# A change to a kernel

A Trainium2 kernel in raw Bass for eight cores. Each change is traced through the code before it is run; then its result is given, and at the end why.

## The inputs

From the reference program:

~~~python
kernel_name = 'mk_seq_postln_d1_jaxref_2048_4cf0e2'
def setup_inputs(seed: int = 0):
    np.random.seed(seed)
    _w = jnp.asarray
    def _L0_attn_setup():
        import jax, jax.numpy as jnp
        import numpy as np
        DIM = 2048
        H = 16
        KV = 4
        D = DIM // H
        G = H // KV
        ROPE_MAX = 2048
        def _rope_cache():
            inv_freq = 1.0 / 10000.0 ** (jnp.arange(0, D, 2, dtype=jnp.float32) / D)
            t = jnp.arange(ROPE_MAX, dtype=jnp.float32)
            freqs = jnp.einsum('i,j->ij', t, inv_freq)
            emb = jnp.concatenate([freqs, freqs], axis=-1)
            return (jnp.cos(emb)[None, None], jnp.sin(emb)[None, None])
        def _rotate_half(x):
            x1, x2 = jnp.split(x, 2, axis=-1)
            return jnp.concatenate([-x2, x1], axis=-1)
        key = jax.random.key(seed)
        ks = jax.random.split(key, 9)
        s = 0.02
        return {'x': jax.random.normal(ks[0], (2, 2048, DIM), dtype=jnp.float32), 'wq': jax.random.normal(ks[1], (DIM, DIM), dtype=jnp.float32) * s, 'bq': jax.random.normal(ks[2], (DIM,), dtype=jnp.float32) * s, 'wk': jax.random.normal(ks[3], (D * KV, DIM), dtype=jnp.float32) * s, 'bk': jax.random.normal(ks[4], (D * KV,), dtype=jnp.float32) * s, 'wv': jax.random.normal(ks[5], (D * KV, DIM), dtype=jnp.float32) * s, 'bv': jax.random.normal(ks[6], (D * KV,), dtype=jnp.float32) * s, 'wo': jax.random.normal(ks[7], (DIM, DIM), dtype=jnp.float32) * s, 'bo': jax.random.normal(ks[8], (DIM,), dtype=jnp.float32) * s}
    _L0_attn_in = _L0_attn_setup()
    def _L0_ffn_setup():
        import jax, jax.numpy as jnp
        import numpy as np
        QMAX = 127.0
        EPS = 1e-08
        def _quant_dequant(v, axis):
            scale = jnp.max(jnp.abs(v), axis=axis, keepdims=True) / QMAX
            scale = jnp.maximum(scale, EPS)
            q = jnp.clip(jnp.round(v / scale), -QMAX, QMAX)
            return q * scale
        def _ste(v, axis):
            return v + jax.lax.stop_gradient(_quant_dequant(v, axis) - v)
        key = jax.random.key(seed)
        k1, k2, k3 = jax.random.split(key, 3)
        H, I = (2048, 5632)
        x = jax.random.normal(k1, (4, 2048, H), dtype=jnp.float32)
        w_gate_up = jax.random.normal(k2, (2 * I, H), dtype=jnp.float32) * H ** (-0.5)
        w_down = jax.random.normal(k3, (H, I), dtype=jnp.float32) * I ** (-0.5)
        return {'x': x, 'w_gate_up': w_gate_up, 'w_down': w_down}
    _L0_ffn_in = _L0_ffn_setup()
    _d = {
        "L0_attn_x": _L0_attn_in["x"],
        "L0_attn_wq": _L0_attn_in["wq"],
        "L0_attn_bq": _L0_attn_in["bq"],
        "L0_attn_wk": _L0_attn_in["wk"],
        "L0_attn_bk": _L0_attn_in["bk"],
        "L0_attn_wv": _L0_attn_in["wv"],
        "L0_attn_bv": _L0_attn_in["bv"],
        "L0_attn_wo": _L0_attn_in["wo"],
        "L0_attn_bo": _L0_attn_in["bo"],
        "L0_ffn_w_gate_up": _L0_ffn_in["w_gate_up"],
        "L0_ffn_w_down": _L0_ffn_in["w_down"],
    }
    _x0 = _d["L0_attn_x"]
    _d["L0_attn_x"] = jax.random.normal(jax.random.fold_in(jax.random.key(seed), 1), (4, 4096, 2048), dtype=_x0.dtype)
    del _x0
    return _d
~~~

## The kernel

This version passes the check below. Parts that the changes do not touch are left out, as marked.

~~~python
import contextlib
import numpy as np
import ml_dtypes
import concourse.bass as bass
import concourse.mybir as mybir
from concourse.bass_utils import run_bass_kernel_spmd
F32 = mybir.dt.float32
BF16 = mybir.dt.bfloat16
F16 = mybir.dt.float16
I32 = mybir.dt.int32
AF = mybir.ActivationFunctionType
ALU = mybir.AluOpType
AX = mybir.AxisListType
# ... lines 14 to 16 left out
        self.S, self.C, self.I, self.H, self.KV, self.TG = (4096, 2048, 5632,
                                                            16, 4, 1024)
        self.T = self.S // 2
        self.D = 128
        self.NC = self.C // 128
# ... lines 22 to 24 left out
        self.NI = self.I // 128
        self.NT = self.T // 128
        self.G = self.H // self.KV
        self.NOB = self.C // 512
def host_consts(cfg):
    D, H, G, TG = cfg.D, cfg.H, cfg.G, cfg.TG
# ... lines 31 to 42 left out
    u = np.arange(TG)[None, :]
    p = np.arange(128)[:, None]
# ... lines 45 to 52 stand in the diff
    for g in range(NG):
# ... lines 54 to 59 left out
class Mem:
    def __init__(self, nc, es, cfg):
        self.nc, self.es = nc, es
        S, T, C, I, H, KV, HD, TG = (cfg.S, cfg.T, cfg.C, cfg.I, cfg.H,
                                     cfg.KV, cfg.D, cfg.TG)
        NC, NS, NG, NI, NT = cfg.NC, cfg.NS, cfg.NG, cfg.NI, cfg.NT
        KVD = KV * HD
        def dram(name, shape, dtp=F32, kind="ExternalInput"):
            return nc.dram_tensor(name, shape, dtp, kind=kind).ap()
        self.xb_d = dram("xb", [8, 4, 128, 2048])
        self.xown_d = dram("x_own", [T, C])
        self.wq_d = dram("wqb", [H, 128, 2048])
# ... lines 72 to 78 stand in the diff
        self.bv_d = dram("bv_r", [1, KVD])
        self.bo_d = dram("bo_r", [1, C])
        self.beta_d = dram("beta", [128, NG * NS])
# ... lines 82 to 88 stand in the diff
        self.x2_d = dram("x2_d", [T, C], BF16, "Internal")
        self.h_d = dram("h_d", [NT, 128, I], F32, "Internal")
        self.w2T_d = dram("w2T_d", [NC, 128, I], BF16, "Internal")
        self.rrow_d = dram("rrow_d", [2, 8, 128], F32, "Internal")
        BASE = 16512
        R2 = 65536
        CO = 131072
        R3 = CO + 4960
        def at(name, off, cols, dtp):
            return nc.alloc_sbuf_tensor_at(name, [128, cols], dtp,
                                           offset=BASE + off)
        co = [CO]
        def const(name, cols, dtp=F32, size=4):
            t = at(name, co[0], cols, dtp)
            co[0] += (cols * size + 31) // 32 * 32
            assert co[0] <= R3
            return t
# ... lines 106 to 112 stand in the diff
        self.esel = const("esel", 64, BF16, 2)
        self.bk = const("bk_s", KV)
# ... lines 115 to 123 left out
        self.qsc = const("qsc", 16)
        self.c1536 = const("c1536", 1)
# ... lines 126 to 133 left out
        self.banks = [self.pS[0][:, 0:512], self.pS[0][:, 512:1024],
                      self.pS[1][:, 0:512], self.pS[1][:, 512:1024],
                      self.pV[:, 0:512], self.pV[:, 512:1024]]
        self.pMh = [self.pM[:, 0:512], self.pM[:, 512:1024]]
# ... lines 138 to 162 left out
        self.xqT = at("xqT", R2, NC * T, BF16)
# ... lines 164 to 167 left out
                    at("ati1", R3 + 53248, 2048, BF16)]
# ... lines 169 to 180 stand in the diff
                    at("wT11", R3 + 36864, C, BF16)]]
        self.rowb = at("rowb", R3 + 20480, T, F32)
        self.hmax = at("hmax", R3 + 40960, T, F32)
        self.w2Ts = at("w2Ts", R3 + 49152, I, BF16)
        self.sg = [at(f"sgl{i}", R3 + 60416 + i * 2048, 512, F32)
                   for i in range(2)]
        self.hab = [at(f"hab{i}", R3 + 64512 + i * 2048, 512, F32)
# ... lines 188 to 205 stand in the diff
        self.slab = [at("slab0", 0, HW * 4, BF16),
# ... lines 207 to 221 left out
    def sem(self, name):
        return self.es.enter_context(self.nc.semaphore(name))
    def sems(self, name, n):
        return [self.sem(f"{name}{i}") for i in range(n)]
# ... lines 226 to 234 left out
def _program(nc, es, cfg, m):
    T, C, I, H, KV = cfg.T, cfg.C, cfg.I, cfg.H, cfg.KV
    NC, NS, NG, NMIX, NI, NT, NOB, G4 = (cfg.NC, cfg.NS, cfg.NG, cfg.NMIX,
                                         cfg.NI, cfg.NT, cfg.NOB, cfg.G)
    TG, S = cfg.TG, cfg.S
    KVD = KV * cfg.D
    NH = NG * H
    NK = NH * NS
    LAG = 3
    NST = 4 * NI
    L = NI - 1
# ... lines 246 to 249 left out
    banks, pMh = m.banks, m.pMh
# ... lines 251 to 263 left out
    w2s0 = [(NST - 24) * b // NC + 4 for b in range(NC)]
# ... lines 265 to 271 stand in the diff
            for j in range(4)]
# ... lines 273 to 275 left out
    def rbuf(r):
        return 0 if r == 1 else r % 4
    def qbuf(r):
        return 0 if r == 1 else r % 2
    def rbuf_before(r):
# ... lines 281 to 286 stand in the diff
        if level == len(levels):
            levels.append(None)
# ... lines 289 to 323 left out
    tile_done = {p: step_of[p, 3] + 1 for p in range(NI)}
    ld_st = m.sems("ld_st", 3)
    ld_const = m.sem("ld_const")
    ld_tab = m.sem("ld_tab")
    ld_wq = m.sems("ld_wq", 2)
    st_rr = m.sems("st_rr", 2)
    ld_rcp = m.sem("ld_rcp")
    st_at = m.sems("st_at", 2)
    cast_wo = m.sem("cast_wo")
    ld_wo = m.sem("ld_wo")
    ld_at = m.sems("ld_at", 2)
    ld_bo = m.sem("ld_bo")
    ld_xt = m.sems("ld_xt", 2)
    st_x2 = m.sem("st_x2")
# ... lines 338 to 343 stand in the diff
    ld_x2 = m.sems("ld_x2", 6)
    st_out = m.sems("st_out", 4)
# ... lines 346 to 351 left out
    p_s = m.sem("p_s")
# ... lines 353 to 364 stand in the diff
    a_wkv = m.sem("a_wkv")
    a_k = m.sem("a_k")
    a_exp = m.sem("a_exp")
# ... lines 368 to 375 stand in the diff
    a_abs = m.sem("a_abs")
# ... lines 377 to 394 left out
    v_pv = m.sem("v_pv")
# ... lines 396 to 400 left out
    v_yn = m.sem("v_yn")
# ... lines 402 to 418 stand in the diff
    v_hs = m.sem("v_hs")
# ... lines 420 to 436 left out
    def sync(e):
# ... lines 438 to 453 left out
        for cc in range(4):
# ... lines 455 to 462 left out
        for cc in range(4):
            stage("v", 0, cc, m.wv_d[cc])
        for cc in range(4):
            load_x(1, cc)
# ... lines 467 to 473 stand in the diff
        def inverse_sums(n):
            r8 = m.rr[0:8, (n % 2) * 128:(n % 2 + 1) * 128]
            row = m.rrow_d[n % 2]
# ... lines 477 to 479 left out
            e.dma_start(out=row, in_=r8).then_inc(st_rr[n % 2], 16)
# ... lines 481 to 516 left out
        def load_xt(tt):
            if tt >= 2:
                e.wait_ge(a_x2, tt - 1)
# ... lines 520 to 522 left out
        def load_w1(r):
            if r >= 2 * NI:
                return
            before = rbuf_before(r)
# ... lines 527 to 534 stand in the diff
            if b:
                e.wait_ge(a_w2q, b)
# ... lines 537 to 541 left out
        for tt in range(NT):
            if tt + 2 < NT:
                e.wait_ge(p_wo, 4 * (tt + 1))
                load_at(tt + 2)
            if tt == NT - 1:
                e.wait_ge(p_wo, 4 * NT)
# ... lines 548 to 553 stand in the diff
            if tt + 2 < NT:
# ... lines 555 to 559 left out
            if tt == 6:
                e.wait_ge(v_at, NH)
# ... lines 562 to 567 stand in the diff
            e.dma_start(out=m.h_d[k * 4:k * 4 + 4, :, p * 128:(p + 1) * 128]
                        .rearrange("q p t -> p q t"),
                        in_=m.hst[s % 4][:].rearrange("p (q t) -> p q t",
                                                      t=128)).then_inc(
                            st_h[s % 4], 16)
# ... lines 573 to 582 left out
        def load_h(n):
# ... lines 584 to 591 left out
            e.dma_start(out=m.hraw[n % 2][:],
                        in_=m.h_d[tt][:, hf * HW:(hf + 1) * HW]).then_inc(
                            ld_h[n % 2], 16)
# ... lines 595 to 620 stand in the diff
                load_slab(0)
            if ee == 2:
# ... lines 623 to 628 left out
            if ee == 7:
                e.wait_ge(p_gu, NST)
# ... lines 631 to 653 left out
        for n, (tg, ob, hf) in enumerate(seq):
# ... lines 655 to 680 left out
    def tensor(e):
        free = [None, None]
        def wait_free(i):
            if free[i] is not None:
                e.wait_ge(free[i][0], free[i][1])
# ... lines 686 to 730 left out
        def q_proj(n, i0, i1):
            g = n // H
            for i in range(i0, min(i1, 2 * NC)):
# ... lines 734 to 743 left out
                if c == NC - 1:
                    mm.then_inc(p_q, 1)
                    free[th] = (v_qp, 2 * n + th + 1)
# ... lines 747 to 753 stand in the diff
                     m.qpre[:, th * 512:(th + 1) * 512], start=True,
# ... lines 755 to 763 left out
        for cc in range(4):
            for kv in range(KV):
                k_mm(0, kv, range(cc * 4, cc * 4 + 4))
        for cc in range(4):
# ... lines 768 to 774 left out
        for cc in range(4):
            for kv in range(KV):
                k_mm(1, kv, range(cc * 4, cc * 4 + 4))
        for tt in range(4):
# ... lines 779 to 852 left out
        for k in range(NK):
# ... lines 854 to 873 left out
            if k >= LAG and j != LAG - 1:
# ... lines 875 to 893 stand in the diff
                e.wait_ge(v_xr, k)
            for j in range(4):
# ... lines 896 to 918 stand in the diff
            e.wait_ge(ld_at[tt % 2], 16 * (tt // 2 + 1))
            for ob in range(NOB):
# ... lines 921 to 928 left out
                i.then_inc(p_wo, 1)
                if ob == 0 and tt in (6, 10, 14):
# ... lines 931 to 961 stand in the diff
            for j in range(4):
# ... lines 963 to 967 left out
            free[0] = (v_hs, 5 * g4 + 1)
        def row(job):
# ... lines 970 to 975 stand in the diff
            i.then_inc(p_row, 1)
# ... lines 977 to 1012 stand in the diff
                    if s >= 3:
                        e.wait_ge(v_h, s - 2)
                    elif s == 0:
# ... lines 1016 to 1022 stand in the diff
                                 m.xqT[:, c * T + k * 512:
                                       c * T + (k + 1) * 512],
# ... lines 1025 to 1032 stand in the diff
                free[0] = (v_xr, 4)
# ... lines 1034 to 1037 left out
        for n, (tg, ob, hf) in enumerate(seq):
# ... lines 1039 to 1065 left out
    def vector(e):
# ... lines 1067 to 1154 left out
        for tt in range(4):
# ... lines 1156 to 1216 left out
        def rows_at(n):
# ... lines 1218 to 1221 left out
            e.tensor_tensor(m.ato[n % 2][:], m.pvraw[:], m.rcp[:],
                            ALU.mult).then_inc(v_at, 1)
        n_mask = 0
        for k in range(NK):
            n, j = divmod(k, NS)
            g, kb = n // H, order[n // H][j]
            if g * NMIX <= kb < (g + 1) * NMIX:
                off = (kb - g * NMIX) * 128
# ... lines 1230 to 1236 stand in the diff
            if n:
# ... lines 1238 to 1273 left out
        tree_last(NH - 1)
# ... lines 1275 to 1336 stand in the diff
            if k == 3:
                e.wait_ge(st_x2, 16 * NT)
            e.wait_ge(v_sx, 4 * k + 4)
            if k:
                e.wait_ge(p_xr, k)
                e.wait_ge(v_xr, k)
# ... lines 1343 to 1352 left out
        for tt in range(NT):
            y = m.xt[tt % 2]
            for ob in range(NOB):
                yb = y[:, ob * 512:(ob + 1) * 512]
                e.wait_ge(p_wo, 4 * tt + ob + 1)
                if ob == 0:
                    e.wait_ge(g_xt, tt + 1)
                e.tensor_tensor(yb, banks[ob], yb, ALU.add).then_inc(v_y, 1)
# ... lines 1361 to 1363 left out
                if ob == 0 and tt in (6, 10, 14):
# ... lines 1365 to 1381 stand in the diff
# ... lines 1382 to 1385 left out
            e.tensor_scalar(y[:], y[:], m.lnst[:, 0:1], m.lnst[:, 3:4],
                            ALU.subtract, ALU.mult).then_inc(v_yn, 1)
            e.wait_ge(v_yn, tt + 1)
            e.reduce_max(m.lnw[:, 0:1], y[:], axis=AX.X,
                         apply_absolute_value=True).then_inc(v_ym, 1)
            e.wait_ge(v_ym, tt + 1)
            e.tensor_scalar(m.sx_all[:, tt:tt + 1], m.lnw[:, 0:1],
                            1.0 / 127.0, 1e-8, ALU.mult, ALU.max).then_inc(
                                v_sx, 1)
            e.wait_ge(v_sx, tt + 1)
            if tt >= 2:
                e.wait_ge(a_q16, tt - 1)
# ... lines 1398 to 1401 left out
            if tt == 1:
# ... lines 1403 to 1414 stand in the diff
            e.wait_ge(ld_w2, 16 * (b + 1))
            e.reduce_max(m.qsc[:, 8 + part:9 + part],
                         m.w2raw[:, part * hw:(part + 1) * hw], axis=AX.X,
                         apply_absolute_value=True).then_inc(v_w2s, 1)
# ... lines 1419 to 1424 left out
            e.tensor_scalar(m.s2a[:, b:b + 1], m.qsc[:, 10:11], 1.0 / 127.0,
                            1e-8, ALU.mult, ALU.max).then_inc(v_w2s, 1)
            e.wait_ge(v_w2s, done + 4)
            if b:
# ... lines 1429 to 1443 stand in the diff
            if s >= 4:
                e.wait_ge(st_h[s % 4], 16 * (s // 4))
# ... lines 1446 to 1452 stand in the diff
# ... lines 1453 to 1455 left out
                                   ALU.mult).then_inc(v_h, 1)
        def h_max(s):
            k = steps[s][1]
            row = m.hmax[:, k * 512:(k + 1) * 512]
# ... lines 1460 to 1484 left out
        def quant_h(n):
            if n >= 2 * NT:
                return
            tt, hf = hseq[n]
# ... lines 1489 to 1492 left out
            e.tensor_tensor(hr3, hr3, bcast3(
                m.rowb[:, tt * 128:(tt + 1) * 128], HI2),
# ... lines 1495 to 1504 stand in the diff
                nn = seq.index(((tt - 5) // 4, NOB - 1, hf))
                e.wait_ge(p_y, 4 * nn + (tt - 5) % 4 + 1)
            e.tensor_scalar(m.hq[tt % 5][hf][:], hr[:], MAGIC, MAGIC,
                            ALU.add, ALU.subtract).then_inc(v_hq, 1)
        for s in range(NST):
# ... lines 1510 to 1559 stand in the diff
                inner(s - 1)
# ... lines 1561 to 1574 stand in the diff
                x_row(3, pMh[0])
            e.wait_ge(p_gu, s + 1)
            if s >= 2:
                e.wait_ge(a_silu, s - 1)
            e.tensor_tensor(m.gt[s % 2][:], pGU[s % 3][:, 0:512],
                            m.rowb[:, k * 512:(k + 1) * 512],
                            ALU.mult).then_inc(v_gt, 1)
# ... lines 1582 to 1592 left out
        for n, (tg, ob, hf) in enumerate(seq):
# ... lines 1594 to 1643 left out
    def scalar(e):
# ... lines 1645 to 1649 left out
        for cc in range(4):
            cast_w("k", cc, m.wkb)
        for cc in range(4):
# ... lines 1653 to 1662 left out
        for k in range(NK):
# ... lines 1664 to 1675 left out
            e.activation(m.pring[:, (k % 12) * TG:(k % 12 + 1) * TG],
# ... lines 1677 to 1729 stand in the diff
                             a_q16, 1)
            if tt:
# ... lines 1732 to 1745 stand in the diff
        def inner_abs(s):
# ... lines 1747 to 1749 left out
            e.activation(m.hab[s % 2][:], m.hst[s % 4][:], AF.Abs, bias=0.0,
                         scale=1.0).then_inc(a_abs, 1)
# ... lines 1752 to 1759 left out
        def row(job, dst):
            e.wait_ge(p_row, job + 1)
            e.activation(dst, pMh[1], AF.Identity, bias=0.0,
                         scale=1.0).then_inc(a_row, 1)
# ... lines 1764 to 1766 left out
        def h_row(g4):
            e.wait_ge(v_gt, NST - 7 + 2 * g4 + 1)
            row(h_job[g4], m.rowb[:, g4 * 512:(g4 + 1) * 512])
# ... lines 1770 to 1815 stand in the diff
            if s >= 2:
                e.wait_ge(v_h, s - 1)
            e.activation(m.sg[s % 2][:], m.gt[s % 2][:], AF.Silu, bias=0.0,
                         scale=m.s1a[:, 2 * p:2 * p + 1]).then_inc(a_silu, 1)
            if ee == 2:
                e.wait_ge(a_w16, 2 * NI)
# ... lines 1822 to 1825 left out
        for n, (tg, ob, hf) in enumerate(seq):
# ... lines 1827 to 1889 left out
        for tt in range(NT):
# ... lines 1891 to 1901 left out
def make_in_maps(cfg, x, wq, bq_, wk, bk_, wv, bv_, wo, bo_, w1, w2,
# ... lines 1903 to 1905 left out
    cc = np.ascontiguousarray
# ... lines 1907 to 1910 left out
    shared = dict(
        wqb=cc(f(wq).T.reshape(16, 128, cfg.H, cfg.D).transpose(2, 1, 0, 3)
# ... lines 1913 to 1920 stand in the diff
        **consts)
    in_maps = []
    for c in range(n_cores):
        b, hf = divmod(c, 2)
# ... lines 1925 to 1927 left out
        in_maps.append(dict(shared, xb=cc(xb.reshape(8, 4, 128, 2048)),
                            x_own=cc(x[b, r:r + cfg.T]),
                            beta=host_beta(cfg, hf)))
# ... lines 1931 to 1934 left out
    cfg = Cfg()
# ... lines 1936 to 1947 left out
~~~

## The check

Each version is built for the chip and then run in the instruction-level simulator with its race detector on. The run must end, and the outputs must be finite and agree with the reference within bounds. A version can fail by a data race, a semaphore race, a deadlock, NaN or inf, wrong values, a read of memory that it has not written, or a refusal by the build. The simulator fills memory that was never written with NaN and refuses most reads of bytes that still belong to an earlier tile.

## Change 1, to the kernel above

~~~diff
--- before.py
+++ after.py
@@ -45,8 +45,7 @@
     mask = np.exp((u >= p).astype(np.float64)).astype(BF)
     return dict(rts=np.ascontiguousarray(rts.reshape(D, H * D)).astype(BF),
                 mask=np.ascontiguousarray(mask),
-                ident_f=np.eye(128, dtype=np.float32),
-                ident_h=np.eye(128, dtype=np.float32).astype(np.float16))
+                ident_f=np.eye(128, dtype=np.float32))
 def host_beta(cfg, core_half):
     NG, NS, T = cfg.NG, cfg.NS, cfg.T
     beta = np.zeros((128, NG * NS), dtype=np.float32)
@@ -72,7 +71,7 @@
         self.wk_d = dram("wkb", [4, 128, 2048])
         self.wv_d = dram("wvb", [4, 128, 2048])
         self.wo_d = dram("woT", [C, C])
-        self.w1_d = dram("w1b", [2 * NI, 128, C])
+        self.w1_d = dram("w1", [2 * I, C])
         self.w2_d = dram("w2", [C, I])
         self.bq_d = dram("bqT", [128, H])
         self.bk_d = dram("bkT", [128, KV])
@@ -82,7 +81,6 @@
         self.rts_d = dram("rts", [128, H * HD], BF16)
         self.mask_d = dram("mask", [128, TG], BF16)
         self.idf_d = dram("ident_f", [128, 128])
-        self.idh_d = dram("ident_h", [128, 128], F16)
         self.out_d = dram("out", [T, C], F32, "ExternalOutput")
         self.wobf_d = dram("wobf_d", [C, C], BF16, "Internal")
         self.at_d = dram("at_d", [NG, H, 128, TG], BF16, "Internal")
@@ -106,7 +104,6 @@
         self.onesb = const("onesb", 128, BF16, 2)
         self.onesf32 = const("onesf32", 128)
         self.idf32 = const("idf32", 128)
-        self.idf16 = const("idf16", 128, F16, 2)
         self.beta = const("beta_s", NG * NS)
         self.bq = const("bq_s", H)
         self.csc = const("csc", 1)
@@ -169,12 +166,16 @@
         self.q16 = [at("q160", R3 + 63488, C, F16),
                     at("q161", R3 + 67584, C, F16)]
         self.x2b = at("x2b", R3 + 71680, C, BF16)
-        self.rows_tmp = at("rows_tmp", R3 + 18432, 512, F32)
+        self.q16i = [at("q16i0", R3 + 63488, C, BF16),
+                     at("q16i1", R3 + 67584, C, BF16)]
+        self.rows_tmp = at("rows_tmp", R3 + 57344, 512, F32)
         self.wraw = ([at("wraw0", R3, C, F32)] +
                      [at(f"wraw{i}", (i - 1) * 8192, C, F32)
                       for i in (1, 2, 3)])
         self.wq16 = [at("wqh0", R3 + 8192, C, F16),
                      at("wqh1", R3 + 28672, C, F16)]
+        self.wqi = [at("wqi0", R3 + 8192, C, BF16),
+                    at("wqi1", R3 + 28672, C, BF16)]
         self.wT = [[at("wT00", R3 + 12288, C, BF16),
                     at("wT01", R3 + 16384, C, BF16)],
                    [at("wT10", R3 + 32768, C, BF16),
@@ -188,18 +189,9 @@
                     for i in range(2)]
         self.hst = [at(f"hst{i}", R3 + 68608 + i * 2048, 512, F32)
                     for i in range(4)]
-        wmxs = [at(f"wmx{i}", 62464 + i * 512, 128, F32) for i in range(2)]
-        wsps = [at(f"wsp{i}", 63488 + i * 512, 128, F32) for i in range(2)]
-        wrows = [at(f"wrow{i}", 64512 + i * 512, 128, F32)
-                 for i in range(2)]
-        wmx_0 = at("wmx_0", R3 + 16384, 128, F32)
-        wrow_0 = at("wrow_0", R3 + 16896, 128, F32)
-        wsp_0 = at("wsp_0", R3 + 17408, 128, F32)
-        self.wmx = lambda r: wmx_0 if r < 2 else wmxs[r % 2]
-        self.wsp = lambda r: wsp_0 if r < 2 else wsps[r % 2]
-        self.wrow = lambda r: wrow_0 if r < 2 else wrows[r % 2]
         self.w2raw = at("w2raw", 24576, I, F32)
         self.w2q16 = at("w2q16", 47104, I, F16)
+        self.w2qi = at("w2qi", 47104, I, BF16)
         self.gt = [at(f"gt{i}", 58368 + i * 2048, 512, F32)
                    for i in range(2)]
         HW = I // 2
@@ -265,7 +257,8 @@
     w2_at = {}
     for b in range(NC):
         for i in range(9):
-            w2_at.setdefault(w2s0[b] + i + (i > 2), []).append((b, i))
+            w2_at.setdefault(w2s0[b] + i, []).append((b, i))
+    W2C = NI // 4 * 128
     seq = [(tg, ob, hf) for tg in range(NT // 4) for ob in range(NOB)
            for hf in range(2)]
     hseq = [(tg * 4 + j, hf) for tg in range(NT // 4) for hf in range(2)
@@ -281,6 +274,9 @@
         return {0: None, 1: 0, 2: None, 3: None, 4: 1, 5: None}.get(r, r - 4)
     def qbuf_before(r):
         return {0: None, 1: 0, 2: 1, 3: None}.get(r, r - 2)
+    def w1_rows(r):
+        row = r // 2 * 128 + r % 2 * I
+        return slice(row, row + 128)
     tree_l0, tree_add, tree_root, root_buf = {}, {}, {}, {}
     spare, levels, carry = [0, 1, 2, 3], [], None
     def settled(buf, level):
@@ -338,6 +334,9 @@
     ld_w1 = m.sems("ld_w1", 4)
     ld_w2 = m.sem("ld_w2")
     st_w2 = m.sem("st_w2")
+    tr_x = m.sem("tr_x")
+    tr_w1 = m.sems("tr_w1", 2)
+    tr_w2 = m.sem("tr_w2")
     st_h = m.sems("st_h", 4)
     ld_slab = m.sems("ld_slab", 3)
     ld_h = m.sems("ld_h", 2)
@@ -353,12 +352,8 @@
     p_pv = m.sem("p_pv")
     p_sum = m.sem("p_sum")
     p_wo = m.sem("p_wo")
-    p_xT = m.sem("p_xT")
     p_xr = m.sem("p_xr")
-    p_wm = m.sem("p_wm")
-    p_wr = m.sem("p_wr")
     p_gu = m.sem("p_gu")
-    p_w2 = m.sem("p_w2")
     p_hm = m.sem("p_hm")
     p_row = m.sem("p_row")
     p_y = m.sem("p_y")
@@ -368,8 +363,6 @@
     a_sd = m.sem("a_sd")
     a_q16 = m.sem("a_q16")
     a_x2 = m.sem("a_x2")
-    a_wsp = m.sem("a_wsp")
-    a_wrow = m.sem("a_wrow")
     a_w16 = m.sem("a_w16")
     a_w2q = m.sem("a_w2q")
     a_silu = m.sem("a_silu")
@@ -402,17 +395,15 @@
     v_ym = m.sem("v_ym")
     v_sx = m.sem("v_sx")
     v_isx = m.sem("v_isx")
-    v_xT = m.sem("v_xT")
+    v_xi = m.sem("v_xi")
     v_xc = m.sem("v_xc")
     v_xr = m.sem("v_xr")
     v_wm = m.sem("v_wm")
-    v_wx = m.sem("v_wx")
     v_s1 = m.sem("v_s1")
     v_is1 = m.sem("v_is1")
-    v_wml = m.sem("v_wml")
-    v_wT = m.sem("v_wT")
+    v_wi = m.sem("v_wi")
     v_w2s = m.sem("v_w2s")
-    v_w2e = m.sem("v_w2e")
+    v_w2i = m.sem("v_w2i")
     v_gt = m.sem("v_gt")
     v_h = m.sem("v_h")
     v_hm = m.sem("v_hm")
@@ -467,7 +458,6 @@
         e.dma_start(out=m.rts[:], in_=m.rts_d).then_inc(ld_tab, 16)
         e.dma_start(out=m.mask[:], in_=m.mask_d).then_inc(ld_tab, 16)
         e.dma_start(out=m.idf32[:], in_=m.idf_d).then_inc(ld_tab, 16)
-        e.dma_start(out=m.idf16[:], in_=m.idh_d).then_inc(ld_tab, 16)
         for o in range(2, 8):
             for cc in range(4):
                 load_x(o, cc)
@@ -527,8 +517,36 @@
             if before is not None:
                 e.wait_ge(a_w16, before + 1)
             b = rbuf(r)
-            e.dma_start(out=m.wraw[b][:], in_=m.w1_d[r]).then_inc(
-                ld_w1[b], 16)
+            e.dma_start(out=m.wraw[b][:], in_=m.w1_d[w1_rows(r), :]
+                        ).then_inc(ld_w1[b], 16)
+        def turn_w1(r):
+            if r >= 2 * NI:
+                return
+            p = r // 2
+            e.wait_ge(v_wi, r + 1)
+            if p >= 2:
+                e.wait_ge(p_gu, tile_done[p - 2])
+            if r == 2:
+                e.wait_ge(a_x2, NT)
+            e.dma_start_transpose(
+                out=m.wT[p % 2][r % 2][:].rearrange("p (c o) -> p c o",
+                                                    o=128),
+                in_=m.wqi[qbuf(r)][:]).then_inc(tr_w1[r % 2], 16)
+        def turn_x(tt):
+            o = m.xqT[:, tt * 128:]
+            e.wait_ge(v_xi, tt + 1)
+            e.dma_start_transpose(
+                out=bass.AP(o.tensor, o.offset,
+                            [[o.ap[0][0], 128], [T, NC], [1, 128]]),
+                in_=m.q16i[tt % 2][:]).then_inc(tr_x, 16)
+        def turn_w2(b, j):
+            e.wait_ge(v_w2i, b + 1)
+            if j == 0 and b:
+                e.wait_ge(st_w2, 16 * b)
+            e.dma_start_transpose(
+                out=m.w2Ts[:, j * W2C:(j + 1) * W2C].rearrange(
+                    "p (c o) -> p c o", o=128),
+                in_=m.w2qi[:, j * W2C:(j + 1) * W2C]).then_inc(tr_w2, 16)
         def load_w2(b):
             if b >= NC:
                 return
@@ -548,6 +566,8 @@
                 for r in (2, 3, 4, 5):
                     load_w1(r)
                 load_w2(0)
+            if tt:
+                turn_x(tt - 1)
             e.wait_ge(a_x2, tt + 1)
             e.dma_start(out=m.x2_d[tt * 128:(tt + 1) * 128, :],
                         in_=m.x2b[:]).then_inc(st_x2, 16)
@@ -562,6 +582,10 @@
                 load_w1(0)
             if tt == 9:
                 load_w1(1)
+            if tt == 11:
+                turn_w1(0)
+            if tt == 15:
+                turn_w1(1)
         def store_h(s):
             p, k = steps[s]
             e.wait_ge(v_h, s + 1)
@@ -595,26 +619,36 @@
         for s in range(NST):
             p, k = steps[s]
             ee = s - (NST - 8)
-            if s == 2:
+            if s == 0:
+                turn_x(NT - 1)
                 load_w1(6)
-            elif s >= 4 and ee < 0:
+            elif s == 1:
+                turn_w1(2)
+                load_w1(7)
+            elif s == 2:
+                turn_w1(3)
+            elif s >= 4 and p < L - 1:
                 if k == 0:
                     load_w1(2 * p + 6)
+                if k == 1:
+                    turn_w1(2 * p + 2)
+                    load_w1(2 * p + 7)
                 if k == 2:
-                    load_w1(2 * p + 7)
+                    turn_w1(2 * p + 3)
+            if ee == 0:
+                turn_w1(2 * L)
+                turn_w1(2 * L + 1)
             for b, i in w2_at.get(s, ()):
                 if i == 2:
                     load_w2(b + 1)
+                if 4 <= i < 8:
+                    turn_w2(b, i - 4)
                 if i == 8:
-                    e.wait_ge(v_w2e, 6 * b + 6)
+                    e.wait_ge(tr_w2, 64 * (b + 1))
                     e.dma_start(out=m.w2T_d[b], in_=m.w2Ts[:]).then_inc(
                         st_w2, 16)
-            if s >= 2:
+            if s >= 1:
                 store_h(s - 1)
-            if s == 2:
-                load_w1(7)
-            if s == 1:
-                store_h(0)
             if ee == 0:
                 e.wait_ge(a_w16, 2 * NI)
                 e.wait_ge(st_w2, 16 * NC)
@@ -747,7 +781,7 @@
         def q_turn(n, th):
             h = n % H
             if n == 0 and th == 0:
-                e.wait_ge(ld_tab, 64)
+                e.wait_ge(ld_tab, 48)
             e.wait_ge(v_qp, 2 * n + th + 1)
             wait_free(th)
             e.matmul(pMh[th], m.rts[:, h * 128:(h + 1) * 128],
@@ -875,19 +909,6 @@
                 values(k - LAG)
         for i in range(LAG):
             values(NK - LAG + i)
-        def x_transposes(tt):
-            for hf in range(2):
-                b = hf if tt < NT - 1 else 0
-                e.wait_ge(a_q16, tt + 1)
-                wait_free(b)
-                ps = pMh[b].bitcast(F16)
-                for j in range(8):
-                    c = hf * 8 + j
-                    i = e.transpose(ps[:, j * 128:(j + 1) * 128],
-                                    m.q16[tt % 2][:, c * 128:(c + 1) * 128],
-                                    m.idf16[:])
-                i.then_inc(p_xT, 1)
-                free[b] = (v_xT, 2 * tt + hf + 1)
         def x_row(k, tmp, ps):
             e.wait_ge(v_xc, k + 1)
             if k:
@@ -896,23 +917,6 @@
                 i = e.transpose(ps[:, j * 128:(j + 1) * 128],
                                 tmp[:, j * 128:(j + 1) * 128], m.idf32[:])
             i.then_inc(p_xr, 1)
-        slot = [(v_pv, NH), banks[5]]
-        def w_max(r):
-            if r >= 2 * NI:
-                return
-            e.wait_ge(v_wm, r + 1)
-            e.wait_ge(*slot[0])
-            e.transpose(slot[1][:, 0:128], m.wmx(r)[:], m.idf32[:]).then_inc(
-                p_wm, 1)
-            slot[0] = (v_wx, r + 1)
-        def w_row(r):
-            if r >= 2 * NI:
-                return
-            e.wait_ge(a_wsp, r + 1)
-            e.wait_ge(*slot[0])
-            e.transpose(slot[1][:, 0:128], m.wsp(r)[:], m.idf32[:]).then_inc(
-                p_wr, 1)
-            slot[0] = (a_wrow, r + 1)
         e.wait_ge(ld_wo, 16)
         e.wait_ge(a_exp, NK)
         for tt in range(NT):
@@ -931,31 +935,8 @@
                     if tt == 6:
                         e.wait_ge(v_pv, NH)
                     x_row(tt // 4 - 1, m.rows_tmp, banks[4])
-                if ob == 0 and tt == 14:
-                    w_row(1)
-                if ob == 2:
-                    if tt == 8:
-                        w_max(0)
-                    if tt == 12:
-                        w_max(1)
-                    if tt == 9:
-                        w_row(0)
-            if tt:
-                x_transposes(tt - 1)
             if tt == 0:
                 sums(NH - 1)
-        slot[:] = [free[1], pMh[1]]
-        def w2_batch(b, j):
-            nb = min(8, NI - j * 8)
-            e.wait_ge(a_w2q, b + 1)
-            wait_free(0)
-            ps = pMh[0].bitcast(F16)
-            for i in range(nb):
-                c = j * 8 + i
-                t = e.transpose(ps[:, i * 128:(i + 1) * 128],
-                                m.w2q16[:, c * 128:(c + 1) * 128], m.idf16[:])
-            t.then_inc(p_w2, 1)
-            free[0] = (v_w2e, 6 * b + j + 1)
         def h_max(g4):
             wait_free(0)
             e.wait_ge(v_hm, hm_count[g4])
@@ -970,6 +951,8 @@
             e.wait_ge(a_cols, job + 1)
             if job:
                 e.wait_ge(a_row, job)
+            else:
+                wait_free(1)
             for j in range(4):
                 i = e.transpose(pMh[1][:, j * 128:(j + 1) * 128],
                                 m.rtmp[:, j * 128:(j + 1) * 128], m.idf32[:])
@@ -977,36 +960,8 @@
         for s in range(NST):
             p, k = steps[s]
             ee = s - (NST - 8)
-            if s == 2:
-                w_row(2)
-            elif s == 3:
-                w_row(4)
-            elif s >= 4 and ee < 0:
-                if k == 0:
-                    w_max(2 * p + 3)
-                if k == 1:
-                    w_row(2 * p + 3)
-                    if p == L - 2:
-                        w_max(2 * L)
-                if k == 2:
-                    if p == L - 2:
-                        w_row(2 * L)
-                        w_max(2 * L + 1)
-                    else:
-                        w_max(2 * p + 4)
-                if k == 3:
-                    w_row(2 * L + 1 if p == L - 2 else 2 * p + 4)
-            for b, i in w2_at.get(s, ()):
-                if i > 2:
-                    w2_batch(b, i - 3)
             for gu in range(2):
-                if gu and s == 1:
-                    w_max(2)
-                    w_max(3)
-                if gu and s == 2:
-                    w_row(3)
-                    w_max(4)
-                e.wait_ge(v_wT, 2 * p + gu + 1)
+                e.wait_ge(tr_w1[gu], 16 * (p + 1))
                 if gu == 0:
                     if k == 3 or s == 0:
                         e.wait_ge(v_xr, k + 1)
@@ -1016,7 +971,7 @@
                         e.wait_ge(v_y, 4 * NT)
                         e.wait_ge(v_xr, 3)
                     if p == 0:
-                        e.wait_ge(v_xT, 2 * (k * 4 + 3) + 2)
+                        e.wait_ge(tr_x, 16 * (k * 4 + 4))
                 for c in range(NC):
                     i = e.matmul(pGU[s % 3][:, gu * 512:(gu + 1) * 512],
                                  m.wT[p % 2][gu][:, c * 128:(c + 1) * 128],
@@ -1025,8 +980,6 @@
                                  start=(c == 0), stop=(c == NC - 1))
                 if gu:
                     i.then_inc(p_gu, 1)
-            if s == 1:
-                x_transposes(NT - 1)
             if s == 2:
                 wait_free(0)
                 x_row(3, m.hst[3], pMh[0])
@@ -1230,7 +1183,7 @@
                 sl = m.pring[:, (k % 12) * TG + off:(k % 12 + 1) * TG]
                 e.wait_ge(a_exp, k + 1)
                 if n_mask == 0:
-                    e.wait_ge(ld_tab, 64)
+                    e.wait_ge(ld_tab, 48)
                 e.tensor_tensor(sl, sl, m.mask[:, 0:TG - off],
                                 ALU.mult).then_inc(v_mask, 1)
                 n_mask += 1
@@ -1275,62 +1228,30 @@
         def absmax(r):
             if r >= 2 * NI:
                 return
+            q = m.qsc[:, r % 4:r % 4 + 1]
             e.wait_ge(ld_w1[rbuf(r)], 16 * w1_load[r])
-            if r >= 1:
-                e.wait_ge(p_wm, 1 if r == 1 else r - 1)
-            e.reduce_max(m.wmx(r)[:],
-                         m.wraw[rbuf(r)][:].rearrange("p (i k) -> p i k",
-                                                      i=128),
-                         axis=AX.X, apply_absolute_value=True).then_inc(
-                             v_wm, 1)
-        def w_scale(r):
-            if r >= 2 * NI:
-                return
-            bank = banks[5] if r < 2 else pMh[1]
-            q = m.qsc[:, r % 4:r % 4 + 1]
-            e.wait_ge(p_wm, r + 1)
-            e.reduce_max(q, bank[:, 0:128], axis=AX.X).then_inc(v_wx, 1)
-            e.wait_ge(v_wx, r + 1)
+            e.reduce_max(q, m.wraw[rbuf(r)][:], axis=AX.X,
+                         apply_absolute_value=True).then_inc(v_wm, 1)
+            e.wait_ge(v_wm, r + 1)
             e.tensor_scalar(m.s1a[:, r:r + 1], q, 1.0 / 127.0, 1e-8,
                             ALU.mult, ALU.max).then_inc(v_s1, 1)
             e.wait_ge(v_s1, r + 1)
             if r >= 4:
-                e.wait_ge(a_wsp, r - 3)
+                e.wait_ge(a_w16, r - 3)
             e.reciprocal(m.qsc[:, 4 + r % 4:5 + r % 4],
                          m.s1a[:, r:r + 1]).then_inc(v_is1, 1)
-        def quant(r):
+        def w_int(r):
             if r >= 2 * NI:
                 return
-            x = m.wraw[rbuf(r)][:].rearrange("p (i k) -> p i k", i=128)
-            rw = m.wrow(r)[:]
-            e.wait_ge(a_wrow, r + 1)
-            e.wait_ge(v_wm, r + 1)
-            e.tensor_tensor(x, x, bass.AP(rw.tensor, rw.offset,
-                                          [[rw.ap[0][0], 128], [1, 128],
-                                           [0, NC]]),
-                            ALU.mult).then_inc(v_wml, 1)
-        def w_out(r):
-            if r >= 2 * NI:
-                return
-            p = r // 2
+            b = qbuf(r)
             e.wait_ge(a_w16, r + 1)
-            if r == 1:
-                e.wait_ge(p_xr, 3)
-                e.wait_ge(v_xr, 3)
-            if p >= 2:
-                e.wait_ge(p_gu, tile_done[p - 2])
-            e.tensor_scalar(m.wT[p % 2][r % 2][:], m.wq16[qbuf(r)][:],
-                            1536.0, None, ALU.subtract).then_inc(v_wT, 1)
-        def x_transposed(tt):
-            for hf in range(2):
-                b = hf if tt < NT - 1 else 0
-                ps = pMh[b].bitcast(F16)
-                o = m.xqT[:, hf * 8 * T + tt * 128:]
-                dst = bass.AP(o.tensor, o.offset,
-                              [[o.ap[0][0], 128], [T, 8], [1, 128]])
-                e.wait_ge(p_xT, 2 * tt + hf + 1)
-                e.tensor_scalar(dst, ps.rearrange("p (k c) -> p k c", k=8),
-                                1536.0, None, ALU.subtract).then_inc(v_xT, 1)
+            e.tensor_scalar(m.wqi[b][:], m.wq16[b][:], 1536.0, None,
+                            ALU.subtract).then_inc(v_wi, 1)
+        def x_int(tt):
+            b = tt % 2
+            e.wait_ge(a_q16, tt + 1)
+            e.tensor_scalar(m.q16i[b][:], m.q16[b][:], 1536.0, None,
+                            ALU.subtract).then_inc(v_xi, 1)
         def x_cols(k, tmp):
             if k == 0:
                 e.wait_ge(v_at, NH)
@@ -1365,17 +1286,13 @@
                     x_row(tt // 4 - 1, banks[4])
                 if ob == 0 and tt in (5, 9, 13):
                     x_cols(tt // 4 - 1, m.rows_tmp)
+                if ob == 1 and tt:
+                    x_int(tt - 1)
                 if ob == 2:
-                    if tt == 8:
-                        w_scale(0)
-                    if tt == 12:
-                        w_scale(1)
                     if tt == 10:
-                        w_out(0)
-                    if tt == 15:
-                        w_out(1)
-            if tt:
-                x_transposed(tt - 1)
+                        w_int(0)
+                    if tt == 14:
+                        w_int(1)
             e.wait_ge(v_bn, 4 * tt + 4)
             e.bn_aggr(m.lnst[:, 0:2],
                       m.bst[:, 0:24].rearrange("p (a b) -> p a b", b=6)
@@ -1403,12 +1320,8 @@
                 rows_at(NH - 1)
             if tt == 7:
                 absmax(0)
-            if tt == 9:
-                quant(0)
             if tt == 11:
                 absmax(1)
-            if tt == 14:
-                quant(1)
         def w2_scale(b, part):
             hw = I // 2
             done = 5 * b
@@ -1429,15 +1342,10 @@
                 e.wait_ge(a_w2q, b)
             e.reciprocal(m.qsc[:, 11:12], m.s2a[:, b:b + 1]).then_inc(
                 v_w2s, 1)
-        def w2_out(b, j):
-            nb = min(8, NI - j * 8)
-            ps = pMh[0].bitcast(F16)
-            e.wait_ge(p_w2, 6 * b + j + 1)
-            if j == 0 and b:
-                e.wait_ge(st_w2, 16 * b)
-            e.tensor_scalar(m.w2Ts[:, j * 1024:j * 1024 + nb * 128],
-                            ps[:, 0:nb * 128], 1536.0, None,
-                            ALU.subtract).then_inc(v_w2e, 1)
+        def w2_int(b):
+            e.wait_ge(a_w2q, b + 1)
+            e.tensor_scalar(m.w2qi[:], m.w2q16[:], 1536.0, None,
+                            ALU.subtract).then_inc(v_w2i, 1)
         def inner(s):
             p, k = steps[s]
             e.wait_ge(a_silu, s + 1)
@@ -1446,7 +1354,7 @@
                 e.wait_ge(a_abs, s - 3)
             elif s == 0:
                 e.wait_ge(st_x2, 16 * NT)
-                e.wait_ge(p_xT, 2 * NT)
+                e.wait_ge(tr_x, 16 * NT)
             elif s == 3:
                 e.wait_ge(p_xr, 4)
             e.scalar_tensor_tensor(m.hst[s % 4][:],
@@ -1495,10 +1403,10 @@
                 ALU.mult).then_inc(v_hx, 1)
             e.wait_ge(v_hx, n + 1)
             if n < 4:
-                e.wait_ge(p_w2, 6 * NC)
                 e.wait_ge(st_w2, 16 * NC)
             if n == 4:
-                e.wait_ge(a_w16, 2 * NI)
+                e.wait_ge(tr_w1[0], 16 * NI)
+                e.wait_ge(tr_w1[1], 16 * NI)
             if n == 6:
                 e.wait_ge(p_gu, NST)
             if tt >= 5:
@@ -1510,50 +1418,41 @@
             p, k = steps[s]
             ee = s - (NST - 8)
             if s == 0:
-                e.wait_ge(p_wo, 4 * NT)
+                x_int(NT - 1)
                 absmax(2)
                 absmax(3)
+            elif s == 1:
+                w_int(2)
             elif s == 2:
-                quant(2)
+                w_int(3)
             elif s == 3:
-                w_out(2)
-                w_out(3)
-                absmax(5)
-            elif s >= 4 and ee < 0:
+                absmax(4)
+            elif p < L - 2:
                 if k == 0:
-                    w_scale(2 * p + 3)
-                    quant(2 * p + 2)
-                    if p == L - 2:
-                        absmax(2 * L)
+                    w_int(2 * p + 2)
+                    absmax(2 * p + 3)
                 if k == 1:
-                    if p == L - 2:
-                        w_scale(2 * L)
-                        absmax(2 * L + 1)
-                    else:
-                        absmax(2 * p + 4)
-                    w_out(2 * p + 2)
+                    w_int(2 * p + 3)
+                if k == 3:
+                    absmax(2 * p + 4)
+            elif p == L - 2:
+                if k == 0:
+                    w_int(2 * L - 2)
+                    absmax(2 * L - 1)
+                if k == 1:
+                    w_int(2 * L - 1)
+                    absmax(2 * L)
                 if k == 2:
-                    if p == L - 2:
-                        w_scale(2 * L + 1)
-                    else:
-                        w_scale(2 * p + 4)
-                    quant(2 * p + 3)
-                    if p == L - 2:
-                        quant(2 * L)
+                    absmax(2 * L + 1)
                 if k == 3:
-                    w_out(2 * p + 3)
-                    if p == L - 2:
-                        quant(2 * L + 1)
-                    else:
-                        absmax(2 * p + 5)
+                    w_int(2 * L)
             elif ee == 0:
-                w_out(2 * L)
-                w_out(2 * L + 1)
+                w_int(2 * L + 1)
             for b, i in w2_at.get(s, ()):
                 if i < 2:
                     w2_scale(b, i)
-                elif i > 2:
-                    w2_out(b, i - 3)
+                if i == 3:
+                    w2_int(b)
             if s >= 2 and ee <= 1:
                 h_max(s - 2)
             if s >= 2:
@@ -1561,14 +1460,6 @@
             if ee >= 1:
                 h_max(s - 1)
             if s == 1:
-                w_scale(2)
-                w_scale(3)
-                absmax(4)
-            if s == 2:
-                quant(3)
-                w_scale(4)
-            if s == 1:
-                x_transposed(NT - 1)
                 inner(0)
                 x_cols(3, m.hst[3])
             if s == 2:
@@ -1677,53 +1568,27 @@
                          m.pS[k % 2][:], AF.Exp,
                          bias=m.betaM[n % 2][:, kb:kb + 1],
                          scale=1.0).then_inc(a_exp, 1)
-        def w_spread(r):
-            if r >= 2 * NI:
-                return
-            i = r % 4
-            e.wait_ge(v_is1, r + 1)
-            if r >= 1:
-                e.wait_ge(p_wr, 1 if r == 1 else r - 1)
-            e.activation(m.wsp(r)[:], m.onesf32[:], AF.Identity, bias=0.0,
-                         scale=m.qsc[:, 4 + i:5 + i]).then_inc(a_wsp, 1)
-        def w_row(r):
-            if r >= 2 * NI:
-                return
-            bank = banks[5] if r < 2 else pMh[1]
-            e.wait_ge(p_wr, r + 1)
-            if r >= 1:
-                e.wait_ge(v_wml, 1 if r == 1 else r - 1)
-            e.activation(m.wrow(r)[:], bank[:, 0:128], AF.Identity, bias=0.0,
-                         scale=1.0).then_inc(a_wrow, 1)
         def quant(r):
             if r >= 2 * NI:
                 return
-            e.wait_ge(v_wml, r + 1)
+            e.wait_ge(v_is1, r + 1)
             before = qbuf_before(r)
             if before is not None:
-                e.wait_ge(v_wT, before + 1)
-            e.activation(m.wq16[qbuf(r)][:].rearrange("p (k i) -> p k i",
-                                                      i=128),
-                         m.wraw[rbuf(r)][:].rearrange("p (i k) -> p k i",
-                                                      i=128),
-                         AF.Identity, bias=m.c1536[:], scale=1.0).then_inc(
+                e.wait_ge(tr_w1[before % 2], 16 * (before // 2 + 1))
+            elif r == 3:
+                e.wait_ge(a_x2, NT)
+            e.activation(m.wq16[qbuf(r)][:], m.wraw[rbuf(r)][:], AF.Identity,
+                         bias=m.c1536[:],
+                         scale=m.qsc[:, 4 + r % 4:5 + r % 4]).then_inc(
                              a_w16, 1)
         for tt in range(NT):
-            if tt == 8:
-                w_spread(0)
-            if tt == 9:
-                w_row(0)
-            if tt == 12:
-                w_spread(1)
-            if tt == 14:
-                w_row(1)
             y = m.xt[tt % 2]
             e.wait_ge(v_ag, tt + 1)
             e.activation(m.lnst[:, 2:3], m.lnst[:, 1:2], AF.Sqrt,
                          bias=m.ceps[:], scale=1.0).then_inc(a_sd, 1)
             e.wait_ge(v_isx, tt + 1)
             if tt >= 2:
-                e.wait_ge(p_xT, 2 * (tt - 1))
+                e.wait_ge(tr_x, 16 * (tt - 1))
             e.activation(m.q16[tt % 2][:], y[:], AF.Identity,
                          bias=m.c1536[:],
                          scale=m.lnw[:, 1 + tt % 2:2 + tt % 2]).then_inc(
@@ -1732,14 +1597,14 @@
                 e.wait_ge(st_x2, 16 * tt)
             e.activation(m.x2b[:], y[:], AF.Identity, bias=0.0,
                          scale=1.0).then_inc(a_x2, 1)
-            if tt == 9:
+            if tt == 8:
                 quant(0)
-            if tt == 14:
+            if tt == 12:
                 quant(1)
         def w2_quant(b):
             e.wait_ge(v_w2s, 5 * b + 5)
             if b:
-                e.wait_ge(p_w2, 6 * b)
+                e.wait_ge(tr_w2, 64 * b)
             e.activation(m.w2q16[:], m.w2raw[:], AF.Identity,
                          bias=m.c1536[:], scale=m.qsc[:, 11:12]).then_inc(
                              a_w2q, 1)
@@ -1770,46 +1635,24 @@
         for s in range(NST):
             p, k = steps[s]
             ee = s - (NST - 8)
-            if s == 2:
-                w_row(2)
+            if s == 0:
                 quant(2)
-            elif s == 3:
-                w_row(4)
-            elif s >= 4 and ee < 0:
+                quant(3)
+            elif s >= 4 and p < L - 1:
                 if k == 0:
-                    w_spread(2 * p + 3)
-                    quant(2 * p + 2)
-                if k == 1:
-                    w_row(2 * p + 3)
-                    if p == L - 2:
-                        w_spread(2 * L)
-                if k == 2:
-                    if p == L - 2:
-                        w_row(2 * L)
-                        w_spread(2 * L + 1)
-                    else:
-                        w_spread(2 * p + 4)
                     quant(2 * p + 3)
-                    if p == L - 2:
+                if p == L - 2:
+                    if k == 1:
                         quant(2 * L)
-                if k == 3:
-                    if p == L - 2:
-                        w_row(2 * L + 1)
+                    if k == 2:
                         quant(2 * L + 1)
-                    else:
-                        w_row(2 * p + 4)
+            if s >= 3 and k == 3 and p < L - 2:
+                quant(2 * p + 4)
             for b, i in w2_at.get(s, ()):
                 if i == 2:
                     w2_quant(b)
             if s >= 2:
                 inner_abs(s - 1)
-            if s == 1:
-                w_spread(2)
-                w_spread(3)
-            if s == 2:
-                w_row(3)
-                quant(3)
-                w_spread(4)
             if s == 1:
                 inner_abs(0)
             e.wait_ge(v_gt, s + 1)
@@ -1913,8 +1756,7 @@
                .reshape(cfg.H, 128, 2048)),
         wkb=chunks(f(wk)), wvb=chunks(f(wv)),
         woT=cc(f(wo).T), w2=cc(f(w2)),
-        w1b=cc(f(w1).reshape(2, cfg.NI, 128, 16, 128)
-               .transpose(1, 0, 4, 2, 3).reshape(2 * cfg.NI, 128, cfg.C)),
+        w1=cc(f(w1)),
         bqT=cc(f(bq_).reshape(cfg.H, cfg.D).T),
         bkT=cc(f(bk_).reshape(cfg.KV, cfg.D).T),
         bv_r=cc(f(bv_).reshape(1, -1)), bo_r=cc(f(bo_).reshape(1, -1)),
~~~

### Trace

1. The hunks, in order.
- `host_consts`, `idh_d`, `idf16`: the fp16 identity goes, along with its load; `ld_tab` thresholds go 64 to 48.
- `w1_d` becomes `[2*I, C]`, read through `w1_rows(r)`.
- `Mem`: adds `q16i`, `wqi`, `w2qi` as BF16 aliases of `q16`, `wq16`, `w2q16`; `rows_tmp` moves to R3+57344; `wmx/wsp/wrow` go.
- `w2_at` loses its gap; `W2C = 11*128 = 1408`.
- Semaphores `tr_x`, `tr_w1[2]`, `tr_w2`, `v_xi`, `v_wi`, `v_w2i` arrive; PE transpose semaphores go.
- Sync: `turn_w1`, `turn_x`, `turn_w2` issue DMA transposes.
- Tensor: transposes go; matmuls wait on `tr_w1` and `tr_x`.
- Vector: `absmax` reduces a whole row; `w_int`, `x_int`, `w2_int` convert in place.
- Scalar: `quant` scales directly; the spread and row work goes.

2. Tables. The sync hunk shows rts, mask and ident_f before the removed load; with four loads the threshold was 64, so one was earlier or one is among unseen lines. Three loads are printed in the context plus the removed one: 3*16 = 48, matching both edited waits.

3. Weight rows. `row = r//2*128 + r%2*I`: r=0 rows 0..127, r=1 rows 5632..5759, r=87 rows 43*128+5632 = 11136..11263, the last of 11264. Output row o sits on the partition, input c on the free dimension. The per-row scale is the old one, since the removed path reduced per output column of the whole tile and transposed the scales; now `s1a[:, r]` is per partition directly, and after the transpose the output is on lhsT's free dimension, so gate output's partition is o. `scale=m.s1a[:, 2*p:2*p+1]` still fits.

4. Transposes' layout. `wqi` is [128 o, 2048 c]. The output is `p (c o)` with 16 blocks: wT[p, c, o] = in[o, c*128+p]. The matmul takes `m.wT[..][:, c*128:(c+1)*128]` as lhsT, contraction on p, in step with `xqT[:, c*T + ...]`. For x, destination steps are [T, 16], [1, 128] from tt*128, so xqT[p, c*T + tt*128 + t]; right. `w2Ts` takes 4 pieces of 1408 columns, 11 blocks each; 4*1408 = 5632. Dtype BF16, partitions 128, SBUF destination and issue from SP are what the Trainium skill requires of a DMA transpose. Offsets: R3 = 136032 plus BASE 16512; 136032/32 = 4251, 16512/32 = 516, the tile offsets are multiples of 32. All transposes run on SP, one stream, so the crossbar warning about two streams is not met.

5. In-place conversion. `e.tensor_scalar(m.wqi[b][:], m.wq16[b][:], 1536.0, ...)` reads and writes the same 2-byte addresses, element for element. The halves in a 2-port mode write exactly what they read, so no overlap shift. fp16 in 1409..1663 has step 1, and integers up to 127 are exact in bf16. The writer of `wq16` increments `a_w16`, and `w_int` waits `a_w16 >= r+1`.

6. x path. `x_int(tt)` waits `a_q16 >= tt+1`, increments v_xi in order; `turn_x(tt)` waits it; ACT's q16 for tt waits `tr_x >= 16*(tt-1)`. For tt=2 that needs 16, meaning turn_x(0). But turn_x(0) and turn_x(1) may both be in flight on `tr_x`: could 16 be reached by parts of two? turn_x(1) waits v_xi>=2. The sync stream: at loop tt, `turn_x(tt-1)` then `e.wait_ge(a_x2, tt+1)`. turn_x(1) is issued in tt=2 after wait a_x2>=2. ACT's q16(2) waits tr_x>=16 and needs v_isx 3. Nothing orders completion of turn_x(0) before turn_x(1) is issued. So sync issues turn_x(0) at tt=1, waits a_x2>=2, st_x2, then turn_x(1) at v_xi>=2. With both in flight, a value of 16 could mix increments of both, and the wait of 16 is for the first.

7. Is there an ordering that closes that? x_int(1) runs on vector at tt=2, ob==1; a_x2(1) on ACT waits `st_x2 >= 16*1`. That covers the x2 store, not the transpose. ACT's q16(2) is what waits tr_x>=16, and x_int(1) needs only a_q16>=2. Thus turn_x(1) can issue before turn_x(0) is known landed. Whether a race detector flags this depends on how increments from one queue are treated. The same shape exists in passing code: `st_x2` is a single semaphore, but each store is issued after a_x2(tt), which itself waited st_x2 >= 16*tt, so it is serialised. `ld_tab` is multiple in flight, waited at the total. `ld_w2`: load b+1 follows consumption. The per-buffer semaphores, `ld_xt[2]`, `ld_w1[4]`, `st_h[4]`, keep one in flight each. So the passing code never waits on a partial value with two in flight, as printed.

8. `tr_w1[2]` splits by r%2. Is turn_w1(r+2) ordered after turn_w1(r) landed? v_wi(r+2) needs a_w16(r+2), whose quant waits `tr_w1[before%2] >= 16*(before//2+1)`, with before = r for r>=4. For r=2, before=1: quant(2) waits tr_w1[1]>=16, not tr_w1[0]. r=2 uses qbuf 0, r=0 and r=1 both use 0; quant(1) waits tr_w1[0]>=16 (before=0). So turn 2 follows. For r=3, before None: but quant(3) follows quant(2) on ACT, which waited tr_w1[1]>=16. Ordered.

9. `tr_w2`: four transposes per b with waits at 64*(b+1) and 64*b; batch b+1 needs v_w2i(b+1), after w2_quant(b+1) waiting 64*(b+1). Totals only, so ordered.

10. Back to `tr_x`, later users: matmul waits 64, 128, 192, 256 at p==0, q16 waits at 16 multiples. At tt=15: 224. For turn_x(14), v_xi>=15 comes from x_int(14), which waits a_q16>=15, hence tr_x>=16*13 = 208. So when turn_x(14) issues, 13 transposes have surely landed and turn_x(13) may be open: two in flight, while q16(15) waits 224, the fourteenth. The wait is met by mixed increments. The Trainium skill warns of exactly this: two DMAs in flight on one semaphore let a wait pass before the first has fully landed, and same-queue issue gives no completion order. If passed early, ACT overwrites `q160` while transpose 0 still reads it.

11. Deadlock check. Sync tt=1 waits v_xi>=1: vector's x_int(0) sits at tt=1 ob 1, needing p_wo 4*1+1+1, which needs load_at from earlier. Vector at tt=1 needs `load_xt(1)`, issued before the loop; at sync tt=1 the loads for tt=2 precede. Sync `turn_w1(0)` at tt=11 needs w_int(0) at vector tt=10, ob 2; a_w16 from quant(0) at ACT tt=8, needs v_is1 from absmax(0) at vector tt=7. turn_w1(1) at tt=15: w_int(1) at vector tt=14, quant(1) at ACT 12 waits tr_w1[0]>=16, issued in sync tt=11. Sync at tt=11 end comes after a_x2>=12, available. No cycle. Sync s=1: turn_w1(2) waits w_int(2) at vector s=1; p_gu not needed as p=1; fine. Before it store_h is not yet needed.

12. Moved `rows_tmp` at R3+57344..59392 lies inside w2Ts (49152..60416). turn_w2's first piece comes long after x_row(2), which needs only tt=14. `q16` region 63488..71680 overlaps sg, hab, hst; inner(0) waits `tr_x >= 256`. `sg1` at 62464..64512 overlaps `q160`; Silu at s=1 follows that through v_h? The Silu at s=1 precedes any v_h wait, but v_gt(1) and matmul of s=0 wait tr_x 64 only; q160's last turn is turn_x(14). quant(3) at s=0 waits a_x2, own ordering; v_gt order follows x_int(15), not turn_x(14) landing. The left-out lines 1770 onward before Silu may close it; unseen.

13. Weighing. The layouts, scales, rows and cycles hold. What stands is `tr_x`: one counter, two transposes open, and intermediate thresholds in `e.wait_ge(tr_x, 16 * (tt - 1))`. It is met on the first loop, at tt=2, on the printed lines, and no other wait orders the two. The forecast is a semaphore race; a data race on `sg1` against `q160` ranks behind it.

Verdict before the run: it fails with a semaphore race (chance of passing: 27 in 100).

### Result

The version failed with a semaphore race.

~~~text
SemaphoreRace: Activation (I-32655) waits for semaphore $126 tr_x >= 16, which can be met by SP (I-527) (incremented it to 16) and also by SP (I-539) (incremented it to 32): on hardware the wait may pass after either.
~~~

## Trying a fix

Steps 6, 7 and 10 found it: the Activation wait `tr_x >= 16` is that of `q16` at `tt` 2, and SP's I-527 and I-539 are `turn_x(0)` and `turn_x(1)`. Each transpose must wait for its predecessors' full count; this also covers the Tensor thresholds.

~~~diff
--- before.py
+++ after.py
@@ -536,4 +536,6 @@
             o = m.xqT[:, tt * 128:]
             e.wait_ge(v_xi, tt + 1)
+            if tt:
+                e.wait_ge(tr_x, 16 * tt)
             e.dma_start_transpose(
                 out=bass.AP(o.tensor, o.offset,
~~~

With `e.wait_ge(tr_x, 16 * tt)` before each issue, every later increment follows the increments that any smaller threshold counts. The wait needs only transposes SP has already issued, so it adds no cycle, and it needs no new semaphore. `sg1` over `q160` is likely safe, since `inner_abs(0)` precedes that Silu and follows `inner(0)`, which waits for all of `tr_x`. The moved `rows_tmp` and left-out lines remain the main risk of a hidden second fault. Chance of passing: 80 in 100.

The patched version passed the check.

The run confirms the added wait; the patched version was not run on a chip. It cures the fault with more order than needed: consecutive x transposes no longer overlap, and SP's later DMAs queue behind the wait. "Each transpose must wait" holds only for one shared counter; one semaphore per buffer would do. `sg1` is safe on printed lines: `v_gt` at 2 follows `inner(0)`, whereas the forecast leaned on a left-out wait in `inner_abs`.

## Why change 1 failed

The rule is in the message and in the Trainium skill's DMA page: two DMAs in flight on one semaphore can fill a count together, and HWDGE completion is not FIFO per issuing engine. Before the change these lines were protected because the Tensor engine did the x transposes and counted them in program order on `p_xT`.

A chip could be harmed: Scalar could rewrite `q160` while transpose 0 still reads it, giving wrong x columns. Not run.

The trace in hindsight. The forecast was right. Step 6 decided it and step 7 confirmed that no other wait orders the pair. Step 8 holds: for tile r+2 `qbuf_before` gives r once r+2 is at least 4, and tiles 2 and 3 are ordered as the step says. Step 10's arithmetic recounts, but its "13 transposes have surely landed" does not follow from the wait for 208 in the failing version: transpose 13 may be open at that wait and fill part of that count. In the patched version it does follow. Step 2 is false in "one was earlier or one is among unseen lines": the diff prints all four loads behind 64. Step 12's doubt about `sg1` against `q160` is false on printed lines: `inner(0)`, which comes before the `v_gt` that Silu at s=1 needs, waits for the full `tr_x` total of 256. Step 12 also calls the lines from 1770 on left out and unseen, but 1770 to 1815 stand in the diff.

To carry over. When a change adds DMAs that count on one semaphore, check for each partial-total wait that every DMA it does not count is ordered after that wait, or after the counted DMAs are known to have landed. Where neither holds, a wait for the earlier total before the issue gives the order; so does one semaphore per buffer, if each buffer's next DMA follows the landing of its last.
